# A change to a kernel

A Trainium2 kernel in raw Bass. Each change is traced through the code before it is run; then its result is given, and at the end why.

## The inputs

From the reference program:

~~~python
kernel_name = 'mk_seq_preln_d1_jaxref_r4_6a69b6'
~~~

The reference program's inputs, by name, type and shape:

~~~text
L0_attn_x: float32 [2, 1024, 512]
L0_attn_w_qkv: float32 [512, 1536]
L0_attn_w_out: float32 [512, 512]
L0_attn_decay_param: float32 [16]
L0_ffn_gate_w: float32 [512, 8]
L0_ffn_w_gate: float32 [8, 512, 352]
L0_ffn_w_up: float32 [8, 512, 352]
L0_ffn_w_down: float32 [8, 352, 512]
L0_ffn_sw_gate: float32 [512, 704]
L0_ffn_sw_up: float32 [512, 704]
L0_ffn_sw_down: float32 [704, 512]
~~~

## The kernel

This version passes the check below. Parts that the changes do not touch are left out, as marked.

~~~python
from contextlib import ExitStack
import concourse.bass as bass
from concourse import mybir
P = 128
F32 = mybir.dt.float32
F32R = mybir.dt.float32r
F16 = mybir.dt.float16
BF16 = mybir.dt.bfloat16
I32 = mybir.dt.int32
U32 = mybir.dt.uint32
ALU = mybir.AluOpType
ACT = mybir.ActivationFunctionType
# ... lines 13 to 19 stand in the diff
    B, S, D = x.shape
    T = B * S
    HEADS = decay.shape[0]
    DH = D // HEADS
    E, _, F = w_gate.shape
    KC = D // P
    NT = T // P
    BLK = 512
    TPB = BLK // P
    NB = T // BLK
    BPS = S // BLK
    HALVES = sw_gate.shape[1] // F
    assert HALVES == 2 and NT % 4 == 0 and D == BLK
    FC = (F + P - 1) // P
    FCOL = [P * c for c in range(FC - 1)] + [F - P]
    OVER = P * FC - F
    TOPK = 2
    JOBS = (TOPK * T - E) // P + E
    JOBS -= 1 if (TOPK * T + E * (P - 1)) // P < JOBS else 0
    JW = JOBS + JOBS % 2
# ... lines 40 to 42 left out
    with ExitStack() as ctx:
        def sb(name, shape, dt=F32, stack=ctx):
            return stack.enter_context(nc.sbuf_tensor(name, shape, dt))
        def psum(name, shape, dt=F32, stack=ctx):
            return stack.enter_context(nc.psum_tensor(name, shape, dt))
        def sem(name):
            return ctx.enter_context(nc.semaphore(name))
# ... lines 50 to 90 left out
        x2 = asb("x2", [P, 2, D])
        xn2 = asb("xn2", [P, 2, D])
# ... lines 93 to 95 left out
        msb = lambda name, shape, dt=F32: sb(name, shape, dt, moe)
        GU = KC * F
        DN = FC * D
        sg = msb("sg", [P, 2, GU])
# ... lines 100 to 110 stand in the diff
        hid_scale = msb("hid_scale", [P, SETS])
        y_scale = msb("y_scale", [P, SETS])
        wg = msb("wg", [P, E, GU])
        wu = msb("wu", [P, E, GU])
        wd = msb("wd", [P, E, DN])
        x_job = msb("x_job", [P, 2, D])
        xT = msb("xT", [P, 2, 2, KC, P], F16)
        silu = msb("silu", [P, F])
        hid = msb("hid", [P, F])
        hidT = msb("hidT", [P, 2, FC, P], F16)
        y_job = msb("y_job", [P, 2, D])
# ... lines 122 to 152 left out
        count = esb("count", [P, E, NT])
# ... lines 154 to 168 left out
        job_silu = msb("job_silu", [P, JW])
        job_hid = msb("job_hid", [P, JW])
        job_y = msb("job_y", [P, JW])
        idx_in = msb("idx_in", [P, 2], I32)
        idx_out = msb("idx_out", [P, 2], I32)
        moe.close()
        pa = ExitStack()
        turn = psum("turn", [P, KC, P], stack=pa)
        RING = 5
        ring = [psum(f"ring{i}", [P, BLK], stack=pa) for i in range(RING)]
        ps_den = psum("ps_den", [P, BLK], stack=pa)
        ps_gate = psum("ps_gate", [P, NT, 4 * E], stack=pa)
        pa.close()
# ... lines 182 to 197 stand in the diff
        blocks = range(NB)
        chunks = range(KC)
        ps_rank, ps_acc = ps_rt[:, 0:2 * P], ps_rt[:, 2 * P:2 * P + 2 * JW]
# ... lines 201 to 213 stand in the diff
        k_item = lambda n, c: items[(n, c, "k")]
        q_item = lambda n, c: items[(n, c, "q")]
        v_item = lambda n, c: items[(n, c, "v")]
        release = []
# ... lines 218 to 228 left out
        def _(pe):
            def split_product(ps, pairs):
# ... lines 231 to 233 left out
                for i, (a, b) in enumerate(steps):
                    ins = pe.matmul(ps, a, b, start=(i == 0), stop=(i == len(steps) - 1))
# ... lines 236 to 240 left out
            def turn_x1(t):
# ... lines 242 to 244 left out
                for k in chunks:
                    ins = pe.transpose(turn[:, k, :], xn[:, k * P:(k + 1) * P], ident[:, :])
                ins.then_inc(s["turned1"], 1)
# ... lines 248 to 257 left out
            def sum_heads(n, c):
                i = n * KC + c
                pe.wait_ge(s["qk_s"], i + 1)
                if n and c == 0:
                    pe.wait_ge(s["den_max"], n)
# ... lines 263 to 279 left out
            def turn_x2(t):
# ... lines 281 to 283 left out
                for k in chunks:
                    ins = pe.transpose(turn[:, k, :], xn2[:, t % 2, k * P:(k + 1) * P], ident[:, :])
                ins.then_inc(s["turned2"], 1)
            def gate(t):
# ... lines 288 to 290 left out
                for k in chunks:
                    ins = pe.matmul(ps_gate[:, t, 0:E], xn2T[:, k, :], gw[:, k, :], start=(k == 0),
                                    stop=(k == KC - 1))
                ins.then_inc(s["gate_mm"], 1)
# ... lines 295 to 300 left out
            for n in blocks:
# ... lines 302 to 313 left out
                pe.wait_ge(s["lo1"], (n + 1) * TPB)
# ... lines 315 to 344 left out
            sum_heads(NB - 1, KC - 1)
            for j in range(TPB):
                if j:
                    gate((NB - 2) * TPB + j - 1)
                turn_x2((NB - 2) * TPB + j)
            gate((NB - 1) * TPB - 1)
# ... lines 351 to 359 stand in the diff
                    pe.wait_ge(s["xT_s"], t)
                for k in chunks:
                    ins = pe.transpose(turn_x[:, k, :], x_job[:, b, k * P:(k + 1) * P], ident[:, :])
                ins.then_inc(s["turned_x"], 1)
            def turn_tile(t, b, first=False):
                turn_job(t, b, "xin", t, first)
            def turn_gathered(r, b):
                turn_job(NT + r, b, "gin", r)
            def product(ps, a, w, n, start, stop):
                steps = [(i, j, k) for k in range(n) for i, j in ((0, 0), (0, 1), (1, 0))]
                for q, (i, j, k) in enumerate(steps):
# ... lines 371 to 393 stand in the diff
                ins = product(ps_y[:, :], [hidT[:, h] for h in range(2)], w, FC, start, stop)
                if stop:
                    ins.then_inc(s["y_mm"], 1)
            halfword = lambda w, j, n, at, m: w.bitcast(F16)[:, j * n + at:j * n + at + m]
            def shared_gu(w, half):
                def chunk(j, k):
                    at = (k % 2) * HALVES * F + half * F
                    return halfword(w[:, k // 2, :], j, GU, at, F)
                return chunk
            def shared_unit(half):
                return shared_gu(sg, half), shared_gu(su, half)
            def shared_down(half):
                return lambda j, c: halfword(sd[:, half, :], j, DN, c * D, D)
            def routed_unit(r):
                e = pe.value_load(job_e[0:1, bass.ds(r, 1)], min_val=0, max_val=E - 1)
                return (lambda j, k: wg16[:, e, j * GU + k * F:j * GU + (k + 1) * F],
                        lambda j, k: wu16[:, e, j * GU + k * F:j * GU + (k + 1) * F])
            def rank_tokens():
                pe.wait_ge(s["picked_s"], 1)
                flat = picked[:, :, :].rearrange("p t e -> p (t e)")
                pe.matmul(ps_rank[:, 0:P], tri[:, :], flat, start=True, stop=True).then_inc(s["route_mm"], 1)
                pe.matmul(ps_rank[:, P:2 * P], ones[:, :], flat, start=True, stop=True).then_inc(s["route_mm"], 1)
            def table_product(m, b, start=False, stop=False):
# ... lines 417 to 492 stand in the diff
            job_step(JOBS - 3, 0)
            job_step(JOBS - 2, 1, ahead=1)
            job_step(JOBS - 1, 0, ahead=0)
        @block.sync
        def _(sp):
# ... lines 498 to 518 left out
            for c in chunks:
                if c == 0:
                    sp.wait_ge(s["w_lo"], KC)
                sp.dma_start(w_raw[:, 0:D], w_out[c * P:(c + 1) * P, :]).then_inc(s["w_out_in"], 16)
                sp.wait_ge(s["w_lo"], KC + c + 1)
            sp.dma_start(gw[:, :, :], gate_w.rearrange("(k p) e -> p k e", p=P)).then_inc(s["gw_in"], 16)
# ... lines 525 to 535 left out
            for n in range(NB + 1):
# ... lines 537 to 539 left out
                if n == NB:
                    sp.wait_ge(s["q_mm"], NB * KC)
                    for dst, src in shared:
                        sp.dma_start(dst, src).then_inc(s["shared_in"], 16)
# ... lines 544 to 555 left out
            for q in range(2):
                sp.wait_ge(s[f"yo{q}"], 16 * ((NT + JOBS - 1 - q) // 2 + 1))
        @block.gpsimd
        def _(pool):
            step = [0]
            def const(ins):
                step[0] += 1
                ins.then_inc(s["cst_a"], 1)
# ... lines 564 to 575 left out
            def rstd_of(mv, ve, rs, gate, value, got, done):
                pool.wait_ge(s[gate], value)
                pool.tensor_scalar(ve, mv, LN_EPS, None, ALU.add).then_inc(s[got], 1)
# ... lines 579 to 597 left out
            for n in range(NB + 2):
                for t in (2, 3):
                    if n >= 2:
                        rstd_2((n - 2) * TPB + t)
# ... lines 602 to 621 stand in the diff
            const(pool.memset(zeros[:, :], 0.0))
            for ap in (out, xn2_d):
                for a in range(8):
                    pool.dma_start(ap[T:ROWS, a * (D // 8):(a + 1) * (D // 8)], zeros[:, :])\
# ... lines 626 to 631 left out
            for ap, pat, b0, mult in ((iota_e, [[1, E]], 0, 0), (iota_j, [[1, JW]], 0, 0),
                                      (iota_p, [[1, P]], 0, 0), (token_1, [[0, TOPK], [P, NT]], 1, 1),
# ... lines 634 to 643 left out
            def gather(r, b, first=False):
                if not first:
                    pool.wait_ge(s[f"gin{b}"], 8 * (r - b))
                pool.tensor_copy(idx_in[:, b:b + 1], job_tok[:, bass.ds(r, 1)]).then_inc(s["idxg_s"], 1)
# ... lines 648 to 651 left out
                pool.indirect_dma_start(x_job[:, b, :], None, xn2_d[:, :],
                                        bass.IndirectOffsetOnAxis(idx_in[:, b:b + 1], 0))\
                    .then_inc(s[f"gin{b}"], 16)
            def scatter(r, b):
                pool.wait_ge(s[f"yo{1 - b}"], 16 * (NT // 2) + 8 * (r + b))
                pool.tensor_copy(idx_out[:, b:b + 1], job_tok[:, bass.ds(r, 1)]).then_inc(s["idxs_s"], 1)
                seen, ready = pool.to_reg(r + 1), pool.to_reg(NT + r + 1)
                pool.wait_ge(s["x2_out0"], 8 * NT)
                pool.wait_ge(s["idxs_s"], seen)
                pool.wait_ge(s["y_s"], ready)
                pool.indirect_dma_start(out[:, :], bass.IndirectOffsetOnAxis(idx_out[:, b:b + 1], 0),
# ... lines 663 to 671 stand in the diff
            for r in range(AHEAD):
                gather(r, r % 2, first=r < 2)
                if r < AHEAD - 1:
                    add_shared(NT - AHEAD + 1 + r)
            with pool.Fori(0, (JOBS - AHEAD) // 2) as i:
# ... lines 677 to 679 left out
            gather(JOBS - 1, 0)
            for r in range(JOBS - AHEAD - 1, JOBS):
                scatter(r, r % 2)
        @block.scalar
        def _(act):
            act.wait_ge(s["dec_in"], 16 * (P // DH))
            act.activation(dec[:, :], dec[:, :], ACT.Exp, scale=-1.0).then_inc(s["dec_e"], 1)
            def hi_x(t):
                act.wait_ge(s["turned1"], t + 1)
                if t >= 2 * TPB:
                    act.wait_ge(s["q_mm"], KC * (t // TPB - 1))
                n, j = t // TPB, t % TPB
                act.copy(xnT_h[:, n % 2, :, j * P:(j + 1) * P], turn[:, :, :]).then_inc(s["hi1"], 1)
            def hi_w(k):
# ... lines 694 to 696 left out
                else:
                    act.wait_ge(s["w_out_in"], 16 * (k - KC + 1))
                    act.copy(wo_h[:, k - KC, :], w_raw[:, 0:D]).then_inc(s["w_hi"], 1)
            def phi_parts(n, c, which):
                i = n * KC + c
                item = k_item if which == 0 else q_item
                act.wait_ge(s["k_mm" if which == 0 else "q_mm"], i + 1)
# ... lines 704 to 709 left out
            def hi_a(n, c):
                i = n * KC + c
                act.wait_ge(s["a_s"], i + 1)
                if n:
                    act.wait_ge(s["out_mm"], n * TPB)
# ... lines 715 to 730 left out
            for n in blocks:
# ... lines 732 to 745 left out
                for j in range(TPB):
                    if n + 1 < NB:
                        hi_x((n + 1) * TPB + j)
# ... lines 749 to 752 left out
                phi_parts(n, 3, 0)
                phi_parts(n, 3, 1)
            for t in range((NB - 2) * TPB, (NB - 1) * TPB):
# ... lines 756 to 762 stand in the diff
                    act.wait_ge(s["over_0"], 1)
                elif x < E and kind == 0:
# ... lines 765 to 773 stand in the diff
                if m:
                    act.wait_ge(s["split_s"], m)
                n = w.shape[1]
                act.activation(planes_of(n)[:, 0, :], w, ACT.Copy, scale=scale[:, x, kind:kind + 1])\
                    .then_inc(s["upper_s"], 1)
# ... lines 779 to 789 stand in the diff
            def move_y(t, b, first=False):
                act.wait_ge(s["y_mm"], t + 1)
                if not first:
                    act.wait_ge(s[f"yo{b}"], 8 * (t - b))
                act.activation(y_job[:, b, :], ps_y[:, :], ACT.Copy, scale=y_scale[:, E:E + 1])\
                    .then_inc(s["y_s"], 1)
            def load_job_x(t, b, first=False):
# ... lines 797 to 825 stand in the diff
                    if t + 3 < NT:
                        load_job_x(t + 3, (t + 3) % 2)
                else:
                    if t == NT - 1:
                        upper_xT(NT + 1, 1)
# ... lines 831 to 842 stand in the diff
            with act.Fori(0, (JOBS - 3) // 2) as i:
                job_step(2 * i, 0)
                job_step(2 * i + 1, 1)
            job_step(JOBS - 3, 0)
            job_step(JOBS - 2, 1, ahead=1)
            job_step(JOBS - 1, 0, ahead=0)
        @block.vector
        def _(dve):
            loc = [0]
            def link(ins):
                loc[0] += 1
                ins.then_inc(s["d_route"], 1)
                dve.wait_ge(s["d_route"], loc[0])
            dve.wait_ge(s["dec_e"], 1)
            dve.tensor_scalar(dec[:, :], dec[:, :], 1.0, None, ALU.add).then_inc(s["dec_1"], 1)
# ... lines 858 to 867 left out
            def norm_x(t):
# ... lines 869 to 873 left out
                dve.tensor_scalar(xn[:, :], x_in[:, b, :], mean_var[:, b, 0:1], rstd[:, b:b + 1],
                                  ALU.subtract, ALU.mult).then_inc(s["xn1"], 1)
# ... lines 876 to 881 left out
            def lo_w(k):
# ... lines 883 to 886 left out
                else:
                    dve.tensor_tensor(wo_l[:, k - KC, :], w_raw[:, 0:D], wo_h[:, k - KC, :].bitcast(F32),
                                      ALU.subtract).then_inc(s["w_lo"], 1)
            def states(n, c):
# ... lines 891 to 897 left out
                dve.scalar_tensor_tensor(out=phi_k[:, :], in0=exp_z[:, 0, :], scalar=1.0, in1=relu_z[:, 0, :],
                                         op0=ALU.min, op1=ALU.add).then_inc(s["phik_s"], 1)
# ... lines 900 to 906 left out
                dve.tensor_tensor_scan(run_k[:, :], dcol, phi_k[:, :], 0.0 if start else carry[:, 0, c:c + 1],
                                       ALU.mult, ALU.add).then_inc(s["sk_s"], 1)
                dve.wait_ge(s["kv_s"], i + 1)
                dve.tensor_tensor_scan(run_kv[:, :], dcol, kv[:, :], 0.0 if start else carry[:, 1, c:c + 1],
                                       ALU.mult, ALU.add).then_inc(s["skv_s"], 1)
            def query(n, c):
                i = n * KC + c
                dve.wait_ge(s["q_act"], i + 1)
                dve.scalar_tensor_tensor(out=phi_q[:, :], in0=exp_z[:, 1, :], scalar=1.0, in1=relu_z[:, 1, :],
                                         op0=ALU.min, op1=ALU.add).then_inc(s["phiq_s"], 1)
# ... lines 917 to 921 left out
                dve.tensor_tensor(qk[:, c % 2, :], phi_q[:, :], run_k[:, :], ALU.mult).then_inc(s["qk_s"], 1)
# ... lines 923 to 927 left out
                dve.tensor_tensor(num[:, n % 2, c, :], phi_q[:, :], run_kv[:, :], ALU.mult).then_inc(s["num_s"], 1)
            def denominators(n):
# ... lines 930 to 932 left out
                dve.tensor_scalar(den[:, :], ps_den[0:HEADS, :], DEN_EPS, None, ALU.max).then_inc(s["den_max"], 1)
                dve.wait_ge(s["den_max"], n + 1)
# ... lines 935 to 937 left out
            def divide(n):
                for c in chunks:
# ... lines 940 to 943 left out
                    dve.tensor_tensor(a, a, ring[items[(n, c, "ex")] % RING][:, :], ALU.mult).then_inc(s["a_s"], 1)
            def lo_a(n):
                for c in chunks:
                    i = n * KC + c
                    dve.wait_ge(s["ah_s"], i + 1)
                    if n:
                        dve.wait_ge(s["out_mm"], n * TPB)
                    dve.tensor_tensor(at_l[:, c, :], num[:, n % 2, c, :], at_h[:, c, :].bitcast(F32), ALU.subtract)\
                        .then_inc(s["al_s"], 1)
            def residual(t):
# ... lines 954 to 959 left out
                n, j = t // TPB, t % TPB
                dve.tensor_tensor(x2[:, b, :], ring[items[(n, j, "out")] % RING][:, :], x_res[:, b, :], ALU.add)\
# ... lines 962 to 966 left out
            def norm_2(t):
                b = t % 2
                dve.wait_ge(s["var2"], t + 1)
                dve.wait_ge(s["rstd2_s"], t + 1)
                if t >= 2:
                    dve.wait_ge(s[f"xn2_out{b}"], 16 * (t // 2))
# ... lines 973 to 978 stand in the diff
            lo_w(0)
            lo_x(0)
            norm_x(1)
# ... lines 982 to 1034 left out
            t = (NB - 2) * TPB
# ... lines 1036 to 1038 left out
            denominators(NB - 1)
            divide(NB - 1)
            lo_a(NB - 1)
            t += TPB
            residual(t)
# ... lines 1044 to 1050 stand in the diff
            dve.wait_ge(s["logit_s"], 1)
            wide = lambda ap: ap.unsqueeze(2).broadcast_to([P, NT, E])
            def softmax_in():
                link(dve.tensor_reduce(row_a[:, :], logits[:, :, :], AX_X, ALU.max))
                dve.tensor_tensor(tab_a[:, :, :], logits[:, :, :], wide(row_a[:, :]), ALU.subtract)\
                    .then_inc(s["rt_exp_in"], 1)
            def softmax_out():
                dve.wait_ge(s["rt_exp"], 1)
                link(dve.tensor_reduce(row_a[:, :], tab_a[:, :, :], AX_X, ALU.add))
                link(dve.reciprocal(row_b[:, :], row_a[:, :]))
                link(dve.tensor_tensor(score[:, :, :], tab_a[:, :, :], wide(row_b[:, :]), ALU.mult))
            def best_two():
                for t in range(NT):
                    ins = dve.max(top[:, t, :], score[:, t, :])
                link(ins)
            def best_experts():
                for t in range(NT):
                    ins = dve.max_index(top_i[:, t, :], top[:, t, :], score[:, t, :])
                link(ins)
            def picks():
# ... lines 1071 to 1074 left out
                for k in range(TOPK):
                    ins = dve.tensor_tensor(pick[:, k], wide(top_f[:, k, :]), over_t, ALU.is_equal)
                link(ins)
                dve.tensor_tensor(picked[:, :, :], pick[:, 0], pick[:, 1], ALU.add).then_inc(s["picked_s"], 1)
            def first_slots():
                dve.wait_ge(s["route_mm"], 2)
# ... lines 1081 to 1113 left out
            def one_hots(m, b):
                at = bass.ds(m, 1)
                dve.wait_ge(s["route_mm"], m + 1)
                dve.tensor_scalar(hot_p[:, b, :], iota_p[:, :], slot_p[:, at], None, ALU.is_equal)
                dve.tensor_scalar(hot_j[:, b, 0, :], iota_j[:, :], slot_j[:, at], token_m[:, at],
                                  ALU.is_equal, ALU.mult)
                dve.tensor_scalar(hot_j[:, b, 1, :], iota_j[:, :], slot_j[:, at], weight_m[:, at],
                                  ALU.is_equal, ALU.mult).then_inc(s["hot_s"], 1)
            def tables():
                dve.wait_ge(s["route_mm"], 2 + TOPK * NT)
                link(dve.tensor_copy(job_tok1[:, :], ps_acc[:, 0:JW]))
                link(dve.tensor_copy(job_w[:, :], ps_acc[:, JW:2 * JW]))
                link(dve.tensor_scalar(job_pad[:, :], job_tok1[:, :], 0.0, spare[:, 0:1], ALU.is_equal, ALU.mult))
# ... lines 1127 to 1162 stand in the diff
                                       job_ec[:, :].unsqueeze(2).broadcast_to([P, JW, E]), ALU.is_equal))
                for out_ap, values in ((job_silu, silu_scale), (job_hid, hid_scale), (job_y, y_scale)):
                    link(dve.tensor_tensor(past[:, :, :], job_is[:, :, :],
                                           values[:, 0:E].unsqueeze(1).broadcast_to([P, JW, E]), ALU.mult))
                    link(dve.tensor_reduce(out_ap[:, :], past[:, :, :], AX_X, ALU.add))
                dve.tensor_tensor(job_y[:, :], job_y[:, :], job_w[:, :], ALU.mult).then_inc(s["tables_s"], 1)
                dve.wait_ge(s["tables_s"], 2)
            def rest_xT(t, b):
# ... lines 1171 to 1182 stand in the diff
                dve.tensor_tensor(hidT[:, 1], turn_h[:, 0:FC, :], hidT[:, 0], ALU.subtract).then_inc(s["hidT_s"], 1)
            def weigh_y(r, b):
                t = NT + r
                dve.wait_ge(s["y_mm"], t + 1)
# ... lines 1187 to 1215 stand in the diff
                if SPLIT_UNIT <= u < SPLIT_UNIT + 3 * E:
                    split(SHARED_PIECES + u - SPLIT_UNIT)
                if u in routing:
                    routing[u]()
                if FIRST_TABLE <= t <= LAST_TABLE:
                    for j in range(2):
                        one_hots(4 * (t - FIRST_TABLE) + 2 * half + j, j)
# ... lines 1223 to 1229 stand in the diff
            with dve.Fori(0, (JOBS - 3) // 2) as i:
                job_step(2 * i, 0)
                job_step(2 * i + 1, 1)
            job_step(JOBS - 3, 0)
            job_step(JOBS - 2, 1, ahead=1)
            job_step(JOBS - 1, 0, ahead=0)
_INS = ['L0_attn_x', 'L0_attn_w_qkv', 'L0_attn_w_out', 'L0_attn_decay_param', 'L0_ffn_gate_w', 'L0_ffn_w_gate',
        'L0_ffn_w_up', 'L0_ffn_w_down', 'L0_ffn_sw_gate', 'L0_ffn_sw_up', 'L0_ffn_sw_down']
def kernel(**inputs):
# ... lines 1239 to 1248 left out
    B, S, D = inputs['L0_attn_x'].shape
# ... lines 1250 to 1253 left out
~~~

## The check

Each version is built for the chip and then run in the instruction-level simulator with its race detector on. The run must end, and the outputs must be finite and agree with the reference within bounds. A version can fail by a data race, a semaphore race, a deadlock, NaN or inf, wrong values, a read of memory that it has not written, or a refusal by the build. The simulator fills memory that was never written with NaN and refuses most reads of bytes that still belong to an earlier tile. The race detector takes semaphore waits and drains, with what follows from them, as order. Queue order serves between TensorE's matmuls and transposes, except in the row-tile case below; on another engine it does not order a compute instruction's write after an earlier compute instruction's read, whatever the distance. It also counts as data races, when nothing orders them, two engines on one PSUM bank and 32-partition quadrant, reads included; two matmuls from different row tiles of one tiling mode into one bank and quadrant; and two Pool instructions in which different Q7 cores both read or both write the same 16 partitions, the cores being counted from each operand's start partition. A wait on an engine's compute instruction covers its earlier compute instructions. Most reads of SBUF or PSUM bytes last written under another tensor's name are refused, padding included.

## Change 1, to the kernel above

~~~diff
--- before.py
+++ after.py
@@ -13,7 +13,7 @@
 AX_X = mybir.AxisListType.X
 LN_EPS = 1e-5
 DEN_EPS = 1e-6
-HID_SCALE = 2.0 ** -33
+HID_SCALE = 2.0 ** -23
 LN_SCALE = 2.0 ** 11
 def preln_decay_attention_moe(nc, x, w_qkv, w_out, decay, gate_w, w_gate, w_up, w_down,
                               sw_gate, sw_up, sw_down, out):
@@ -100,11 +100,11 @@
         su = msb("su", [P, 2, GU])
         sd = msb("sd", [P, HALVES, DN])
         planes = msb("planes", [P, 2, DN], F16)
-        junk = msb("junk", [P, DN], BF16)
         SETS = E + 1
-        mag = msb("mag", [P, SETS, 3, 2])
-        mag_all = msb("mag_all", [P, SETS, 3, 2])
-        mag_max = msb("mag_max", [P, SETS, 3])
+        squares = msb("squares", [P, DN], BF16)
+        ones_h = msb("ones_h", [P, P], BF16)
+        col_max = msb("col_max", [P, SETS, 3])
+        half_exp = msb("half_exp", [P, SETS, 3], I32)
         scale = msb("scale", [P, SETS, 3])
         unscale = msb("unscale", [P, SETS, 3])
         silu_scale = msb("silu_scale", [P, SETS])
@@ -182,16 +182,17 @@
         pm = ExitStack()
         turn_x = psum("turn_x", [P, KC, P], stack=pm)
         turn_h = psum("turn_h", [P, 4, P], stack=pm)
-        ps_g = [psum(f"ps_g{i}", [P, 512], stack=pm) for i in range(2)]
-        ps_u = [psum(f"ps_u{i}", [P, 512], stack=pm) for i in range(2)]
+        ps_g = psum("ps_g", [P, 512], stack=pm)
+        ps_u = psum("ps_u", [P, 512], stack=pm)
         ps_y = psum("ps_y", [P, D], stack=pm)
         ps_rt = psum("ps_rt", [P, 512], stack=pm)
+        ps_norm = psum("ps_norm", [P, 512], stack=pm)
         pm.close()
         names = """w_in w_out_in w_hi w_lo consts dec_in dec_e dec_1 dec_ok gw_in xl0 xl1 stat1 var1 veps1 rstd1
             xn1 turned1 hi1 lo1 k_mm v_mm q_mm k_act q_act phik_s kv_s sk_s skv_s carry_s phiq_s qk_s num_s
             den_mm den_max rden_s ex_mm a_s ah_s al_s out_mm xr0 xr1 x2_s stat2 var2 veps2 rstd2_s xn2_s
             turned2 xn2T_s gate_mm logit_s x2_out0 x2_out1 xn2_out0 xn2_out1 pad_out cst_a cst_b
-            shared_in over_0 w0 w1 w2 w3 w4 w5 w6 w7 mag_s mag_all_s set_s upper_s split_s abs_s d_set d_route rt_exp rt_exp_in picked_s hot_s route_mm tables_s
+            shared_in over_0 w0 w1 w2 w3 w4 w5 w6 w7 square_s norm_mm max_s set_s upper_s split_s abs_s d_set d_route rt_exp rt_exp_in picked_s hot_s route_mm tables_s
             xin0 xin1 gin0 gin1 turned_x xTh_s xT_s g_mm u_mm silu_s hid_s turned_h hidTh_s hidT_s y_mm y_s idxg_s idxs_s yo0 yo1""".split()
         s = {n: sem(n) for n in names}
         block = ctx.enter_context(nc.Block())
@@ -201,13 +202,14 @@
         SHARED_DMAS = 2 + 2 * HALVES
         FIRST_TABLE = 4
         LAST_TABLE = FIRST_TABLE + TOPK * NT // 4 - 1
-        assert JOBS % 2 == 1 and FIRST_TABLE % 2 == 0 and LAST_TABLE % 2 == 1 and LAST_TABLE < NT - 3
+        assert JOBS % 2 == 1 and LAST_TABLE < NT - 2
         pieces = [(E, kind, h, w[:, h]) for kind, w in enumerate((sg, su, sd)) for h in range(2)]
         SHARED_PIECES = len(pieces)
         pieces += [(e, kind, 0, w[:, e]) for e in range(E) for kind, w in enumerate((wg, wu, wd))]
         SPLIT_UNIT = 6
-        MAG_UNIT = 1
-        assert SPLIT_UNIT + 3 * E <= HALVES * NT - 1
+        NORM_UNIT = 1
+        assert SPLIT_UNIT >= NORM_UNIT + 5 and SPLIT_UNIT + 3 * E <= HALVES * NT - 1
+        norm_unit = lambda u: SHARED_PIECES + u - NORM_UNIT if NORM_UNIT <= u < NORM_UNIT + 3 * E else None
         def planes_of(n):
             return planes[:, :, :].rearrange("p a n -> p (a n)")[:, 0:2 * n].rearrange("p (a n) -> p a n", a=2)
         items = {}
@@ -351,9 +353,26 @@
             expand(NB - 1)
             for j in range(TPB):
                 output(NB - 1, j)
+            def column_norms(m):
+                x, kind, h, w = pieces[m]
+                pe.wait_ge(s["square_s"], m + 1)
+                if m == 0:
+                    pe.wait_ge(s["den_max"], NB)
+                elif x < E or (kind and h == 0):
+                    pe.wait_ge(s["max_s"], kind if x == E else 3 + 3 * x + kind)
+                first, last = x < E or h == 0, x < E or h == 1
+                n = F if kind < 2 else D
+                count = w.shape[1] // n
+                for k in range(count):
+                    ins = pe.matmul(ps_norm[:, 0:n], ones_h[:, :], squares[:, k * n:(k + 1) * n],
+                                    start=(first and k == 0), stop=(last and k == count - 1))
+                ins.then_inc(s["norm_mm"], 1)
             for t in range((NB - 1) * TPB, NT):
                 turn_x2(t)
                 gate(t)
+                if t < NT - 1:
+                    for m in range(2):
+                        column_norms(2 * (t - (NB - 1) * TPB) + m)
             def turn_job(t, b, sem_in, n_in, first=False):
                 pe.wait_ge(s[f"{sem_in}{b}"], 8 * (n_in - b) + 16)
                 if not first:
@@ -371,23 +390,23 @@
                     ins = pe.matmul(ps, a[i][:, k, :], w(j, k), start=(start and q == 0),
                                     stop=(stop and q == len(steps) - 1))
                 return ins
-            def gate_product(u, b, t, tb, w, first=False):
+            def gate_product(u, t, tb, w, first=False):
                 pe.wait_ge(s["xT_s"], t + 1)
                 if not first:
-                    pe.wait_ge(s["silu_s"], u - 1)
-                product(ps_g[b][:, 0:F], [xT[:, tb, h] for h in range(2)], w, KC, True, True).then_inc(s["g_mm"], 1)
-            def up_product(u, b, tb, w, first=False):
+                    pe.wait_ge(s["silu_s"], u)
+                product(ps_g[:, 0:F], [xT[:, tb, h] for h in range(2)], w, KC, True, True).then_inc(s["g_mm"], 1)
+            def up_product(u, tb, w, first=False):
                 if not first:
-                    pe.wait_ge(s["hid_s"], u - 1)
-                product(ps_u[b][:, 0:F], [xT[:, tb, h] for h in range(2)], w, KC, True, True).then_inc(s["u_mm"], 1)
-            def turn_hidden(u, b, first=False):
+                    pe.wait_ge(s["hid_s"], u)
+                product(ps_u[:, 0:F], [xT[:, tb, h] for h in range(2)], w, KC, True, True).then_inc(s["u_mm"], 1)
+            def turn_hidden(u, first=False):
                 pe.wait_ge(s["hid_s"], u + 1)
                 if not first:
                     pe.wait_ge(s["hidT_s"], u)
                 for c, col in enumerate(FCOL):
                     ins = pe.transpose(turn_h[:, c, :], hid[:, col:col + P], ident[:, :])
                 ins.then_inc(s["turned_h"], 1)
-            def down_product(u, b, t, w, start, stop, first=False):
+            def down_product(u, t, w, start, stop, first=False):
                 pe.wait_ge(s["hidT_s"], u + 1)
                 if start and not first:
                     pe.wait_ge(s["y_s"], t)
@@ -417,76 +436,54 @@
                 pe.wait_ge(s["hot_s"], m + 1)
                 pe.matmul(ps_acc[:, :], hot_p[:, b, :], hot_j[:, b].rearrange("p a j -> p (a j)"),
                           start=start, stop=stop).then_inc(s["route_mm"], 1)
-            def tile_steps(t, b, routing, first=False, last=False):
-                u = 2 * t
-                gate_w, up_w = shared_unit(1)
-                gate_product(u + 1, 1, t, b, gate_w, first)
-                turn_hidden(u, 0, first)
-                up_product(u + 1, 1, b, up_w, first)
-                if last:
-                    turn_gathered(0, 1 - b)
+            wg16, wu16, wd16 = (w[:, :, :].bitcast(F16) for w in (wg, wu, wd))
+            pe.wait_ge(s["split_s"], 2)
+            turn_tile(0, 0, True)
+            gate_w, up_w = shared_unit(0)
+            gate_product(0, 0, 0, gate_w, True)
+            pe.wait_ge(s["split_s"], 4)
+            up_product(0, 0, up_w, True)
+            for u in range(HALVES * NT):
+                t, half = u // 2, u % 2
+                t_next = (u + 1) // 2
+                if u + 1 < HALVES * NT:
+                    gate_w, up_w = shared_unit(1 - half)
                 else:
-                    turn_tile(t + 1, 1 - b)
-                down_product(u, 0, t, shared_down(0), True, False, first)
-                routing(0)
-                if last:
+                    pe.wait_ge(s["split_s"], len(pieces))
+                    pe.wait_ge(s["tables_s"], 1)
                     gate_w, up_w = routed_unit(0)
-                else:
-                    gate_w, up_w = shared_unit(0)
-                gate_product(u + 2, 0, t + 1, 1 - b, gate_w)
-                turn_hidden(u + 1, 1)
-                up_product(u + 2, 0, 1 - b, up_w)
-                if last:
-                    turn_gathered(1, b)
-                down_product(u + 1, 1, t, shared_down(1), False, True)
-                routing(1)
-            wg16, wu16, wd16 = (w[:, :, :].bitcast(F16) for w in (wg, wu, wd))
-            no_routing = lambda half: None
-            turn_tile(0, 0, True)
-            pe.wait_ge(s["split_s"], SHARED_PIECES)
-            gate_w, up_w = shared_unit(0)
-            gate_product(0, 0, 0, 0, gate_w, True)
-            up_product(0, 0, 0, up_w, True)
-            tile_steps(0, 0, no_routing, first=True)
-            tile_steps(1, 1, lambda half: rank_tokens() if half == 0 else None)
-            tile_steps(2, 0, no_routing)
-            tile_steps(3, 1, no_routing)
-            def open_tables(half):
-                for j in range(2):
-                    table_product(2 * half + j, j, start=(half == 0 and j == 0))
-            def close_tables(half):
-                for j in range(2):
-                    m = TOPK * NT - 4 + 2 * half + j
-                    table_product(m, j, stop=(half == 1 and j == 1))
-            tile_steps(FIRST_TABLE, 0, open_tables)
-            tile_steps(FIRST_TABLE + 1, 1, lambda half: [table_product(4 + 2 * half + j, j) for j in range(2)])
-            with pe.Fori(FIRST_TABLE // 2 + 1, LAST_TABLE // 2) as i:
-                for b in range(2):
-                    t = 2 * i + b
-                    tile_steps(t, b, lambda half: [table_product(4 * (t - FIRST_TABLE) + 2 * half + j, j)
-                                                   for j in range(2)])
-            tile_steps(LAST_TABLE - 1, 0, lambda half: [table_product(TOPK * NT - 8 + 2 * half + j, j)
-                                                        for j in range(2)])
-            tile_steps(LAST_TABLE, 1, close_tables)
-            with pe.Fori((LAST_TABLE + 1) // 2, NT // 2 - 1) as i:
-                for b in range(2):
-                    tile_steps(2 * i + b, b, no_routing)
-            tile_steps(NT - 2, 0, no_routing)
-            pe.wait_ge(s["split_s"], len(pieces))
-            pe.wait_ge(s["tables_s"], 1)
-            tile_steps(NT - 1, 1, no_routing, last=True)
+                gate_product(u + 1, t_next, t_next % 2, gate_w)
+                turn_hidden(u, u == 0)
+                up_product(u + 1, t_next % 2, up_w)
+                if half == 0 and t < NT - 1:
+                    turn_tile(t + 1, (t + 1) % 2)
+                elif half == 0:
+                    turn_gathered(0, 0)
+                elif t == NT - 1:
+                    turn_gathered(1, 1)
+                if u == 0:
+                    pe.wait_ge(s["split_s"], SHARED_PIECES)
+                down_product(u, t, shared_down(half), half == 0, half == 1, t == 0)
+                if u == 2:
+                    rank_tokens()
+                if FIRST_TABLE <= t <= LAST_TABLE:
+                    for j in range(2):
+                        m = 4 * (t - FIRST_TABLE) + 2 * half + j
+                        table_product(m, j, start=m == 0, stop=m == TOPK * NT - 1)
+                if norm_unit(u) is not None:
+                    column_norms(norm_unit(u))
             def job_step(r, b, ahead=2):
                 u = HALVES * NT + r
                 if ahead >= 1:
                     gate_w, up_w = routed_unit(r + 1)
-                    gate_product(u + 1, 1 - b, NT + r + 1, 1 - b, gate_w)
-                turn_hidden(u, b)
+                    gate_product(u + 1, NT + r + 1, 1 - b, gate_w)
+                turn_hidden(u)
                 if ahead >= 1:
-                    up_product(u + 1, 1 - b, 1 - b, up_w)
+                    up_product(u + 1, 1 - b, up_w)
                 if ahead >= 2:
                     turn_gathered(r + 2, b)
                 e = pe.value_load(job_e[0:1, bass.ds(r, 1)], min_val=0, max_val=E - 1)
-                down_product(u, b, NT + r, lambda j, c: wd16[:, e, j * DN + c * D:j * DN + (c + 1) * D], True, True)
+                down_product(u, NT + r, lambda j, c: wd16[:, e, j * DN + c * D:j * DN + (c + 1) * D], True, True)
             with pe.Fori(0, (JOBS - 3) // 2) as i:
                 job_step(2 * i, 0)
                 job_step(2 * i + 1, 1)
@@ -602,20 +599,14 @@
                 if n + 1 < NB:
                     for t in range(TPB):
                         rstd_1((n + 1) * TPB + t)
+                if n == NB:
+                    pool.wait_ge(s["q_mm"], NB * KC)
+                    for h in range(HALVES):
+                        pool.memset(sd[0:OVER, h, (FC - 1) * D:DN], 0.0)
+                    pool.memset(ones_h[:, :], 1.0).then_inc(s["over_0"], 1)
                 for t in (0, 1):
                     if 1 <= n <= NB:
                         rstd_2((n - 1) * TPB + t)
-            pool.wait_ge(s["q_mm"], NB * KC)
-            for h in range(HALVES):
-                ins = pool.memset(sd[0:OVER, h, (FC - 1) * D:DN], 0.0)
-            ins = pool.memset(mag[:, :, :, :], 0.0)
-            ins.then_inc(s["over_0"], 1)
-            def total(x, n):
-                pool.wait_ge(s["mag_s"], n)
-                pool.partition_all_reduce(mag_all[:, x].rearrange("p k h -> p (k h)"),
-                                          mag[:, x].rearrange("p k h -> p (k h)"), P, bass.bass_isa.ReduceOp.max)\
-                    .then_inc(s["mag_all_s"], 1)
-            total(E, SHARED_PIECES)
             pool.wait_ge(s["gate_mm"], NT)
             stores_done(pool)
             pool.memset(wd[0:OVER, :, (FC - 1) * D:DN], 0.0).then_inc(s["over_0"], 1)
@@ -663,9 +654,6 @@
                                         y_job[:, b, :], None, compute_op=ALU.add).then_inc(s[f"yo{b}"], 16)
             AHEAD = 4
             for t in range(NT - AHEAD + 1):
-                for e in range(E):
-                    if (MAG_UNIT + 3 * e + 2) // 2 == t:
-                        total(e, SHARED_PIECES + 3 * e + 3)
                 add_shared(t)
             pool.wait_ge(s["tables_s"], 1)
             pool.wait_ge(s["pad_out"], 16 * 16)
@@ -756,7 +744,7 @@
                 move_xn2T(t)
             for c in chunks:
                 hi_a(NB - 1, c)
-            def magnitudes(m):
+            def square(m):
                 x, kind, h, w = pieces[m]
                 if m == 0:
                     act.wait_ge(s["shared_in"], 16 * SHARED_DMAS)
@@ -765,9 +753,8 @@
                     act.wait_ge(s[f"w{x}"], 16 * 4)
                     act.wait_ge(s["over_0"], 2)
                 if m:
-                    act.wait_ge(s["mag_s"], m)
-                n = w.shape[1]
-                act.activation(junk[:, 0:n], w, ACT.Abs, accum_out=mag[:, x, kind, h:h + 1]).then_inc(s["mag_s"], 1)
+                    act.wait_ge(s["norm_mm"], m)
+                act.activation(squares[:, 0:w.shape[1]], w, ACT.Square).then_inc(s["square_s"], 1)
             def upper(m):
                 x, kind, h, w = pieces[m]
                 act.wait_ge(s["set_s"], 1 if x == E else x + 2)
@@ -779,11 +766,11 @@
             def upper_xT(t, b):
                 act.wait_ge(s["turned_x"], t + 1)
                 act.activation(xT[:, b, 0], turn_x[:, :, :], ACT.Copy, scale=LN_SCALE).then_inc(s["xTh_s"], 1)
-            def gate_silu(u, b, by, first=False):
+            def gate_silu(u, by, first=False):
                 act.wait_ge(s["g_mm"], u + 1)
                 if not first:
                     act.wait_ge(s["hid_s"], u)
-                act.activation(silu[:, :], ps_g[b][:, 0:F], ACT.Silu, scale=by).then_inc(s["silu_s"], 1)
+                act.activation(silu[:, :], ps_g[:, 0:F], ACT.Silu, scale=by).then_inc(s["silu_s"], 1)
             def upper_hidT(u, first=False):
                 act.wait_ge(s["turned_h"], u + 1)
                 act.copy(hidT[:, 0], turn_h[:, 0:FC, :]).then_inc(s["hidTh_s"], 1)
@@ -797,29 +784,33 @@
                 if not first:
                     act.wait_ge(s["turned_x"], t - 1)
                 act.dma_start(x_job[:, b, :], xn2_d[bass.ds(t * P, P), :]).then_inc(s[f"xin{b}"], 16)
-            for m in range(SHARED_PIECES):
-                magnitudes(m)
+            square(0)
             for t in range((NB - 1) * TPB, NT):
                 move_xn2T(t)
+                for m in (1, 2):
+                    if 2 * (t - (NB - 1) * TPB) + m < SHARED_PIECES:
+                        square(2 * (t - (NB - 1) * TPB) + m)
+            upper(0)
             act.wait_ge(s["gate_mm"], NT)
             stores_done(act)
             load_job_x(0, 0, True)
             load_job_x(1, 1, True)
-            for m in range(SHARED_PIECES):
-                upper(m)
+            upper(1)
             act.wait_ge(s["rt_exp_in"], 1)
             act.activation(tab_a[:, :, :], tab_a[:, :, :], ACT.Exp).then_inc(s["rt_exp"], 1)
             upper_xT(0, 0)
             load_job_x(2, 0)
+            for m in range(2, SHARED_PIECES):
+                upper(m)
             shared_by = silu_scale[:, E:E + 1]
-            gate_silu(0, 0, shared_by, True)
+            gate_silu(0, shared_by, True)
             for u in range(HALVES * NT):
                 t, half = u // 2, u % 2
                 if u + 1 < HALVES * NT:
-                    gate_silu(u + 1, 1 - half, shared_by)
+                    gate_silu(u + 1, shared_by)
                 else:
                     act.wait_ge(s["tables_s"], 2)
-                    gate_silu(u + 1, 0, job_silu[:, 0:1])
+                    gate_silu(u + 1, job_silu[:, 0:1])
                 upper_hidT(u)
                 if half == 0:
                     upper_xT(t + 1, (t + 1) % 2)
@@ -831,12 +822,12 @@
                     move_y(t, t % 2, first=t < 2)
                 if SPLIT_UNIT <= u < SPLIT_UNIT + 3 * E:
                     upper(SHARED_PIECES + u - SPLIT_UNIT)
-                if MAG_UNIT <= u < MAG_UNIT + 3 * E:
-                    magnitudes(SHARED_PIECES + u - MAG_UNIT)
+                if norm_unit(u) is not None:
+                    square(norm_unit(u))
             def job_step(r, b, ahead=2):
                 u = HALVES * NT + r
                 if ahead >= 1:
-                    gate_silu(u + 1, 1 - b, job_silu[:, bass.ds(r + 1, 1)])
+                    gate_silu(u + 1, job_silu[:, bass.ds(r + 1, 1)])
                 upper_hidT(u)
                 if ahead >= 2:
                     upper_xT(NT + r + 2, b)
@@ -973,6 +964,40 @@
                     dve.wait_ge(s["turned2"], t - 1)
                 dve.tensor_scalar(xn2[:, b, :], x2[:, b, :], mean_var2[:, b, 0:1], rstd2[:, b:b + 1],
                                   ALU.subtract, ALU.mult).then_inc(s["xn2_s"], 1)
+            setn = [0]
+            def set_link(ins):
+                setn[0] += 1
+                ins.then_inc(s["d_set"], 1)
+                dve.wait_ge(s["d_set"], setn[0])
+            def column_max(x, kind):
+                n = F if kind < 2 else D
+                dve.wait_ge(s["norm_mm"], 2 * (kind + 1) if x == E else SHARED_PIECES + 3 * x + kind + 1)
+                dve.tensor_reduce(col_max[:, x, kind:kind + 1], ps_norm[:, 0:n], AX_X, ALU.max).then_inc(s["max_s"], 1)
+            def set_scales(x, n):
+                dve.wait_ge(s["max_s"], 3 * n)
+                big, he, sc, un = col_max[:, x, :], half_exp[:, x, :], scale[:, x, :], unscale[:, x, :]
+                bits = lambda ap: ap.bitcast(I32)
+                set_link(dve.tensor_scalar(big, big, 2.0 ** -120, None, ALU.max))
+                set_link(dve.tensor_scalar(he, bits(big), 24, None, ALU.arith_shift_right))
+                set_link(dve.tensor_scalar(bits(un), he, 50, None, ALU.add))
+                set_link(dve.tensor_scalar(bits(un), bits(un), 1 << 23, None, ALU.mult))
+                set_link(dve.tensor_scalar(bits(sc), bits(un), -1, (127 + 127) << 23, ALU.mult, ALU.add))
+                dve.tensor_scalar(silu_scale[:, x:x + 1], un[:, 0:1], 1.0 / LN_SCALE, None, ALU.mult)
+                dve.tensor_scalar(hid_scale[:, x:x + 1], sc[:, 0:1], HID_SCALE / LN_SCALE, None, ALU.mult)
+                set_link(dve.tensor_scalar(y_scale[:, x:x + 1], un[:, 0:1], un[:, 1:2], 1.0 / HID_SCALE,
+                                           ALU.mult, ALU.mult))
+                dve.tensor_tensor(y_scale[:, x:x + 1], y_scale[:, x:x + 1], un[:, 2:3], ALU.mult)\
+                    .then_inc(s["set_s"], 1)
+                dve.wait_ge(s["set_s"], n)
+            def split(m):
+                x, kind, h, w = pieces[m]
+                n = w.shape[1]
+                both = planes_of(n)
+                dve.wait_ge(s["upper_s"], m + 1)
+                dve.scalar_tensor_tensor(out=both[:, 1, :], in0=w, scalar=scale[:, x, kind:kind + 1],
+                                         in1=both[:, 0, :], op0=ALU.mult, op1=ALU.subtract).then_inc(s["abs_s"], 1)
+                dve.wait_ge(s["abs_s"], m + 1)
+                dve.tensor_copy(w.bitcast(F16), both.rearrange("p a n -> p (a n)")).then_inc(s["split_s"], 1)
             stats_x(0)
             stats_x(1)
             norm_x(0)
@@ -1044,7 +1069,12 @@
             for j in range(1, TPB):
                 residual(t + j)
                 norm_2(t + j - 1)
+                if j >= 2:
+                    column_max(E, j - 2)
             norm_2(NT - 1)
+            column_max(E, 2)
+            set_scales(E, 1)
+            split(0)
             dve.wait_ge(s["gate_mm"], NT)
             dve.tensor_copy(logits[:, :, :], ps_gate[:, :, 0:E]).then_inc(s["logit_s"], 1)
             stores_done(dve)
@@ -1127,36 +1157,6 @@
                 dve.scalar_tensor_tensor(out=job_tok[:, :], in0=job_tok1[:, :], scalar=-1.0, in1=job_pad[:, :],
                                          op0=ALU.add, op1=ALU.add).then_inc(s["tables_s"], 1)
                 dve.wait_ge(s["tables_s"], 1)
-            setn = [0]
-            def set_link(ins):
-                setn[0] += 1
-                ins.then_inc(s["d_set"], 1)
-                dve.wait_ge(s["d_set"], setn[0])
-            def set_scales(x, n):
-                dve.wait_ge(s["mag_all_s"], n)
-                bits = lambda ap: ap.bitcast(I32)
-                big, sc, un = mag_max[:, x, :], scale[:, x, :], unscale[:, x, :]
-                set_link(dve.tensor_tensor(big, mag_all[:, x, :, 0], mag_all[:, x, :, 1], ALU.max))
-                set_link(dve.tensor_scalar(big, big, 2.0 ** -100, None, ALU.max))
-                set_link(dve.tensor_scalar(bits(big), bits(big), 0x7f800000, None, ALU.bitwise_and))
-                set_link(dve.tensor_scalar(bits(sc), bits(big), -1, (127 + 127 + 14) << 23, ALU.mult, ALU.add))
-                set_link(dve.tensor_scalar(bits(un), bits(sc), -1, (127 + 127) << 23, ALU.mult, ALU.add))
-                dve.tensor_scalar(silu_scale[:, x:x + 1], un[:, 0:1], 1.0 / LN_SCALE, None, ALU.mult)
-                dve.tensor_scalar(hid_scale[:, x:x + 1], sc[:, 0:1], HID_SCALE / LN_SCALE, None, ALU.mult)
-                set_link(dve.tensor_scalar(y_scale[:, x:x + 1], un[:, 0:1], un[:, 1:2], 1.0 / HID_SCALE,
-                                           ALU.mult, ALU.mult))
-                dve.tensor_tensor(y_scale[:, x:x + 1], y_scale[:, x:x + 1], un[:, 2:3], ALU.mult)\
-                    .then_inc(s["set_s"], 1)
-                dve.wait_ge(s["set_s"], n)
-            def split(m):
-                x, kind, h, w = pieces[m]
-                n = w.shape[1]
-                both = planes_of(n)
-                dve.wait_ge(s["upper_s"], m + 1)
-                dve.scalar_tensor_tensor(out=both[:, 1, :], in0=w, scalar=scale[:, x, kind:kind + 1],
-                                         in1=both[:, 0, :], op0=ALU.mult, op1=ALU.subtract).then_inc(s["abs_s"], 1)
-                dve.wait_ge(s["abs_s"], m + 1)
-                dve.tensor_copy(w.bitcast(F16), both.rearrange("p a n -> p (a n)")).then_inc(s["split_s"], 1)
             def job_scales():
                 dve.wait_ge(s["set_s"], E + 1)
                 link(dve.tensor_tensor(job_is[:, :, :], iota_e[:, :].unsqueeze(1).broadcast_to([P, JW, E]),
@@ -1171,12 +1171,12 @@
                 dve.wait_ge(s["xTh_s"], t + 1)
                 dve.scalar_tensor_tensor(out=xT[:, b, 1], in0=turn_x[:, :, :], scalar=LN_SCALE, in1=xT[:, b, 0],
                                          op0=ALU.mult, op1=ALU.subtract).then_inc(s["xT_s"], 1)
-            def hidden(u, b, by, first=False):
+            def hidden(u, by, first=False):
                 dve.wait_ge(s["silu_s"], u + 1)
                 dve.wait_ge(s["u_mm"], u + 1)
                 if not first:
                     dve.wait_ge(s["turned_h"], u)
-                dve.scalar_tensor_tensor(out=hid[:, :], in0=ps_u[b][:, 0:F], scalar=by, in1=silu[:, :],
+                dve.scalar_tensor_tensor(out=hid[:, :], in0=ps_u[:, 0:F], scalar=by, in1=silu[:, :],
                                          op0=ALU.mult, op1=ALU.mult).then_inc(s["hid_s"], 1)
             def rest_hidT(u):
                 dve.wait_ge(s["hidTh_s"], u + 1)
@@ -1187,29 +1187,30 @@
                 dve.wait_ge(s[f"yo{b}"], 8 * (t - b))
                 dve.tensor_scalar(y_job[:, b, :], ps_y[:, :], job_y[:, bass.ds(r, 1)], None, ALU.mult)\
                     .then_inc(s["y_s"], 1)
-            set_scales(E, 1)
-            for m in range(SHARED_PIECES):
+            softmax_in()
+            split(1)
+            rest_xT(0, 0)
+            for m in range(2, SHARED_PIECES):
                 split(m)
-                if m == 0:
-                    softmax_in()
             softmax_out()
             best_two()
-            rest_xT(0, 0)
             shared_by = hid_scale[:, E:E + 1]
-            hidden(0, 0, shared_by, True)
+            hidden(0, shared_by, True)
             routing = {0: best_experts, 1: picks, 3: first_slots, 4: slots, 5: job_experts,
                        2 * LAST_TABLE + 2: tables, HALVES * NT - 2: job_scales}
             for u in range(HALVES * NT):
                 t, half = u // 2, u % 2
                 rest_hidT(u)
                 if u + 1 < HALVES * NT:
-                    hidden(u + 1, 1 - half, shared_by)
+                    hidden(u + 1, shared_by)
                 else:
-                    hidden(u + 1, 0, job_hid[:, 0:1])
+                    hidden(u + 1, job_hid[:, 0:1])
                 if half == 0:
                     rest_xT(t + 1, (t + 1) % 2)
                 elif t == NT - 1:
                     rest_xT(NT + 1, 1)
+                if norm_unit(u - 1) is not None:
+                    column_max((u - 1 - NORM_UNIT) // 3, (u - 1 - NORM_UNIT) % 3)
                 for e in range(E):
                     if u == SPLIT_UNIT + 3 * e - 1:
                         set_scales(e, e + 2)
@@ -1223,7 +1224,7 @@
             def job_step(r, b, ahead=2):
                 rest_hidT(HALVES * NT + r)
                 if ahead >= 1:
-                    hidden(HALVES * NT + r + 1, 1 - b, job_hid[:, bass.ds(r + 1, 1)])
+                    hidden(HALVES * NT + r + 1, job_hid[:, bass.ds(r + 1, 1)])
                 if ahead >= 2:
                     rest_xT(NT + r + 2, b)
                 weigh_y(r, b)
~~~

### Trace

1. Hunks, in the diff's order.
- `HID_SCALE` goes from 2^-33 to 2^-23.
- SBUF: `junk`, `mag`, `mag_all`, `mag_max` become `squares`, `ones_h`, `col_max`, `half_exp`.
- PSUM: `ps_g` and `ps_u` lose their pairs, and `ps_norm` is new. Semaphores `square_s`, `norm_mm`, `max_s` are new.
- Asserts, `NORM_UNIT` and `norm_unit` change.
- PE: `column_norms` is new, bank indices are dropped, waits become `u`, and one unrolled loop replaces `tile_steps` and its Foris.
- Pool: the memsets move into `n == NB`, and `total` is removed.
- ACT: `square` replaces `magnitudes`; `upper(0)` runs earlier.
- DVE: `column_max` is new, `set_scales` is rewritten, and `split(0)` runs earlier.

2. PSUM banks. Stack `pa` holds turn 0, ring 1-5, ps_den 6, ps_gate 7. Stack `pm` now holds turn_x 0, turn_h 1, ps_g 2, ps_u 3, ps_y 4, ps_rt 5, ps_norm 6: seven banks. `ps_norm` is used while attention still runs, so does it meet `ps_den`? `column_norms(0)` has `pe.wait_ge(s["den_max"], NB)`, and den_max rises at the last DVE read of ps_den. Banks 0-5 are first rewritten after `split_s` 2, which follows every residual in DVE program order. Bank 7 is not reused, so the logits copy meets no PE write.

3. Is the ps_norm handshake complete? Shared pieces: m=0,1 are kind 0, m=2,3 kind 1, m=4,5 kind 2. m=1 continues the group with start False. m=2 waits max_s 1, and m=4 waits max_s 2. `column_max(E, kind)` waits norm_mm 2, 4, 6. Routed m=6 waits max_s 3 and m=7 waits 4; their reads wait norm_mm 7 and 8. Writer and reader alternate each time. The open group across h=0 and h=1 has no other matmul between, so no start clears its bits.

4. Is `squares` reused safely? `square(m)` waits norm_mm m, so `column_norms(m-1)` has read it. PE waits square_s m+1. `ones_h` is written by Pool with over_0; square(0) waits over_0 1 and PE follows through square_s. One increment on the last memset covers the `sd` memsets before it.

5. Startup deadlock, with t0..t3 the last block.
- PE: turn t0, gate t0, norms 0,1; t1, norms 2,3; t2, norms 4,5; t3.
- ACT: square 0, move t0, square 1,2, move t1, square 3,4, move t2, square 5, move t3, upper 0.
- DVE: norm_2(t0); norm_2(t1), max 0; norm_2(t2), max 1; norm_2(t3), max 2, scales, split 0.

max 0 needs norms 1, which needs square 1, after move t0 and turn t0: available. Norms 2 needs max 0 and square 2. max 1 needs norms 3 and square 3, after move t1, with turn t1 fed by the earlier norm_2(t1). max 2 needs square 5, after move t2. upper(0) needs set_s 1, and DVE reaches that without t3's gate. No cycle.

6. Does Pool's wait on q_mm inside the loop block anything? It comes after `rstd_2((NB-2)*TPB+2)` and `+3`, and before the last block's rstd, which q_mm does not need. It closes.

7. SBUF aliasing. `planes` and the scales are now written before `stores_done`. The old code wrote `junk`, just above `planes`, and `mag` and `mag_all`, after q_mm. New writes reach through y_scale, about 930 bytes past the old start of `mag`; the old early writes reached about 440. The attention layout there is left out, so a live buffer in that gap cannot be excluded from the print. Nothing printed shows one, and the large weight planes that q_mm frees are likely to lie there. The bytes total falls slightly (540 to 472), so space is no matter.

8. Opening of the shared loop. `shared_gu` reads `w[:, k // 2]`, both pieces, so gate needs split_s 2 and up 4, exactly the waits printed; the wait for 6 covers both of down's pieces. DVE does softmax_in, split 1, rest_xT(0). ACT does upper 1, Exp, upper_xT(0), which needs turned_x 1; PE gives it after split_s 2. Then uppers 2-5 meet splits 2-5. hidden(0) follows silu 0 and u_mm 1. No wait points backward.

9. Single banks. `gate_product(u)` waits silu_s u, meaning silu of u-1 has read ps_g. `up_product(u)` waits hid_s u. In trip u=0: gate 1 (silu_s 1), turn 0 (hid_s 1), up 1 (hid_s 1), turn tile 1, down 0. Trip 1 asks xT_s 2; turn_tile(1) was in trip 0. xT of tile t-1 is overwritten only after turned_x t+2, which PE issues behind tile t-1's products. `hidT` is rewritten after turned_h u+1, behind down u-1. The race of the dropped pair does not arise.

10. Middle trip. With NT=16 and E=8 (they fit ps_gate's bank and the asserts) take u=8. PE: gate 9, turn 8, up 9, turn tile 5, down, table products 0 and 1, norms 13. DVE: rest, hidden 9, rest_xT, column_max for m=12, set_scales(1), split 8, one_hots. Is set_scales(1, 3) supplied? It waits max_s 9, and e=1 kind 2 is m=11, squared at unit 6 and read by DVE at 7. ACT's upper(8) needs set_s for e=0, already set at u=5. PE's norms 13 waits square at ACT's end and max 12 earlier in DVE's same trip. No cycle.

11. Last trip u=31: split_s 30, last split at u=29. tables_s 1 is raised at u=24. turn_gathered(0) at u=30 and (1) at u=31 give xT_s 17 and 18. job_step(0) asks silu_s 33 and xT_s 18, both supplied. The removed mag_s and mag_all_s waits have no printed survivor.

12. Values. Norm² has biased exponent e, and `he` is floor(e/2). un = 2^(he+50-127), so with norm² in [1,2) he=63 and un=2^-14. Scaled column norm is below 2^14.5 = 23170, under fp16's 65504. |x|² ≤ 512, so |hid| ≤ 2^9·2^29·2^-23 = 2^15. It fits. Typical hid near 2^4 leaves the low plane well above the subnormals. Shared `sg` sums both halves' columns together, which only overestimates. y_scale = un0·un1·un2/HID_SCALE undoes the factors.

13. Integer steps: he+50 and times 2^23 have at most eight significant bits, as has 254·2^23, so the fp32 path the Trainium skill describes for VectorE is exact. The shift acts on raw int32 bits, legal as the Trainium skill describes raw-bit mode. Each dependent step has `set_link`. Square writes bf16 to SBUF; matmul takes bf16 pairs into fp32, n ≤ 512.

14. Weighing. No fault is found. The riskiest access is PE's first write to ps_norm over ps_den's bank, closed by `pe.wait_ge(s["den_max"], NB)`. The remaining doubt is the unseen attention layout under the early scale and plane writes. The forecast is that it should pass.

Verdict before the run: it passes the check (chance of passing: 83 in 100).

### Result

The version passed the check.

## Why change 1 passed

A near version deadlocked:

~~~text
DeadlockException: Deadlock detected!
simulate(): machine quiescent with 28 timeline(s) still parked — deadlock:
  core 0 I-1209: parked on SemWait { wait: SyncWait { sync_type: semaphore, id: 150, ant_name: Some("xn2T_s"), wait_mode: sem_ge_imm, wait_value: Some(13), wait_reg: None }, receive_overhead_ns: 29 }
  core 0 I-3959: parked on SemWait { wait: SyncWait { sync_type: semaphore, id: 148, ant_name: Some("xn2_s"), wait_mode: sem_ge_imm, wait_value: Some(15), wait_reg: None }, receive_overhead_ns: 0 }
[cut]
~~~

From that version to this one:

~~~diff
--- before.py
+++ after.py
@@ -600,11 +600,12 @@
                     for t in range(TPB):
                         rstd_1((n + 1) * TPB + t)
+                if n == NB:
+                    pool.wait_ge(s["q_mm"], NB * KC)
+                    for h in range(HALVES):
+                        pool.memset(sd[0:OVER, h, (FC - 1) * D:DN], 0.0)
+                    pool.memset(ones_h[:, :], 1.0).then_inc(s["over_0"], 1)
                 for t in (0, 1):
                     if 1 <= n <= NB:
                         rstd_2((n - 1) * TPB + t)
-            pool.wait_ge(s["q_mm"], NB * KC)
-            for h in range(HALVES):
-                pool.memset(sd[0:OVER, h, (FC - 1) * D:DN], 0.0)
-            pool.memset(ones_h[:, :], 1.0).then_inc(s["over_0"], 1)
             pool.wait_ge(s["gate_mm"], NT)
             stores_done(pool)
~~~

The place most easily broken is Pool's signal `over_0`, on which the shared column norms depend. `square(0)` waits `over_0` 1. `column_norms(0)` and `column_norms(1)` need `square_s`, and DVE's `column_max(E, 0)` waits `norm_mm` 2. DVE issues that wait after `residual(t + 2)` and `norm_2(t + 1)`, but before `residual(t + 3)`.

In the near version the memsets stood after the whole `range(NB + 2)` loop. Its last trip runs `rstd_2` for the last block's tiles 2 and 3. Tile 3's statistics come from DVE only behind `column_max(E, 0)`. So Pool waits for DVE, DVE for PE, PE for ACT, and ACT for `over_0`.

The message fits NT = 16. `xn2T_s` 13 is likely PE's `gate(12)`, held because `square(0)` precedes `move_xn2T(12)` on ACT. `xn2_s` 15 waits for `norm_2(14)`, which is issued behind the blocked `column_max`; its waiter is not named.

Under `if n == NB:` the memsets need `q_mm` and, ahead of it on Pool's queue, the `rstd_2` of the previous block's tiles 2 and 3, and come before any `rstd_2` of the last block. The projections behind `q_mm` do not need those, so the cycle is gone. The rule is code order: an engine does not pass its own unmet wait.

On a chip. No chip run of this version is shown, and a pass in the simulator leaves that open.

The trace in hindsight. The forecast was right. Step 6 decided it: it places the memsets before the last block's `rstd_2`, which is what removes the cycle. It tested only whether `q_mm` blocks Pool, though. Step 5 listed PE, ACT and DVE without Pool, so it never showed that `column_max(E, 0)` needs `over_0` before `residual(NT - 1)`. Step 14 named the `ps_norm` bank as the riskiest access instead. The recounts hold: seven PSUM banks, 540 against 472 bytes, 30 pieces, `max_s` 9, and the 2^15 bound. Step 7 rested on left-out layout; the result settles that doubt for the simulator. Step 10's NT = 16 was an assumption, and the message agrees with it. Step 12's typical size of hid was a guess.

To carry over. When work is moved earlier on several engines behind one setup signal, place that signal's producer in the same trace, and check that no wait ahead of it on its own queue depends on work queued behind the signal's consumers.
